# A change to a kernel

A Trainium2 kernel in raw Bass. Each change is traced through the code before it is run; then its result is given, and at the end why.

## The inputs

From the reference program:

~~~python
kernel_name = 'mk_lm_tower_d1_tok_ids1024_r4_1a863f'
~~~

The reference program's inputs, by name, type and shape:

~~~text
x: int32 [4, 512]
L0_tok_v: float32 [512, 1]
L0_tok_Wk: float32 [256, 256]
L0_tok_Wq: float32 [256, 256]
L0_tok_Wv: float32 [256, 256]
L0_attn_qkv_w: float32 [768, 256]
L0_attn_qkv_b: float32 [768]
L0_attn_out_w: float32 [256, 256]
L0_attn_out_b: float32 [256]
L0_ffn_W1: float32 [1024, 256]
L0_ffn_b1: float32 [1024]
L0_ffn_W2: float32 [256, 1024]
L0_ffn_b2: float32 [256]
L0_ffn_scale: float32 []
~~~

## The kernel

This version passes the check below. Parts that the changes do not touch are left out, as marked.

~~~python
from contextlib import ExitStack
from itertools import islice
import numpy as np
import concourse.bass as bass
from concourse import mybir
F32 = mybir.dt.float32
F32R = mybir.dt.float32r
I32 = mybir.dt.int32
ALU = mybir.AluOpType
ACT = mybir.ActivationFunctionType
AX = mybir.AxisListType
P = 128
B, T = 4, 512
D = 256
HID = 1024
HEADS, HD = 16, 16
NT = T // P
ND = D // P
NH = HID // P
GH = 4
NG = HEADS // GH
GR = GH * HD
VW = 32
MAXROW = 96
STK = MAXROW + 2
SLOTS = 3
LEAD = 24
EARLY = 3
WIDE = 44
GELUS = 4
EPS = 1e-5
PROBS = 3
RING = 2
def tower_kernel(nc, A):
    ctx = ExitStack()
    with ctx:
        def sb(name, shape, dt=F32):
            return ctx.enter_context(nc.sbuf_tensor(name, shape, dt))
        def sem(name):
            return ctx.enter_context(nc.semaphore(name))
        one_r = sb("one_r", [P, P], F32R)
        ident = one_r[:, :].bitcast(F32)
        causal = sb("causal", [P, P])
        iota_free = sb("iota_free", [P, D])
        row_id = sb("row_id", [P, ND])
        minus_half = sb("minus_half", [P, NT])
        toep = [sb(f"toep_{c}", [P, T], F32R) for c in "hl"]
        g_mat = [sb(f"g_mat_{c}", [P, ND, D], F32R) for c in "hl"]
        wvT = [sb(f"wvT_{c}", [P, ND, D], F32R) for c in "hl"]
        wqkvT = [sb(f"wqkvT_{c}", [P, ND, 3 * D], F32R) for c in "hl"]
        woT = [sb(f"woT_{c}", [P, ND, D], F32R) for c in "hl"]
        qk_bias = sb("qk_bias", [P, 4])
        v_bias = sb("v_bias", [P, D])
        out_bias = sb("out_bias", [P, D])
        b1_col = sb("b1_col", [P, NH])
        b2_row = sb("b2_row", [P, D])
        scale = sb("scale", [P, 1])
        idx_row = sb("idx_row", [P, T], I32)
        idx_col_i = sb("idx_col_i", [P, (B + 1) * NT], I32)
        idx_col = sb("idx_col", [P, (B + 1) * NT])
        onehot = sb("onehot", [P, NT, D], F32R)
        onehotT = sb("onehotT", [P, ND, T], F32R)
        pool_a = sb("pool_a", [P, 8192], F32R)
        tok = sb("tok", [P, NT, D])
        tok_n = sb("tok_n", [P, NT, D])
        qk = [sb(f"qk_{c}", [P, 4, T], F32R) for c in "hl"]
        h = sb("h", [P, NT, D])
        xn = sb("xn", [P, NT, D])
        xT = [sb(f"xT_{c}", [P, ND, T], F32R) for c in "hl"]
        stats = sb("stats", [P, NT, 6])
        mean_var = sb("mean_var", [P, NT, 2])
        var_eps = sb("var_eps", [P, NT])
        rstd = sb("rstd", [P, NT])
        shift = sb("shift", [P, NT])
        table_switch = sb("table_switch", [P, 1])
        k_stack = sb("k_stack", [P, SLOTS, GH * T], F32R)
        q_stack = sb("q_stack", [P, SLOTS, GH * T], F32R)
        v_ext = sb("v_ext", [P, NT, HEADS, VW])
        probs = sb("probs", [P, PROBS * GH * T])
        row_max = sb("row_max", [P, 2, GH * NT])
        neg_max = [sb(f"neg_max_{c}", [GH * NT, 2, P], F32R) for c in "hl"]
        attT = sb("attT", [P, T])
        inv_sum = sb("inv_sum", [P, NT, GH])
        odd_scaled = sb("odd_scaled", [P, ND, 8])
        hidT = [sb(f"hidT_{c}", [P, RING, T], F32R) for c in "hl"]
        def cut(pool, at, *shape):
            n = int(np.prod(shape))
            names = " ".join(f"d{i}" for i in range(len(shape)))
            sizes = {f"d{i}": s for i, s in enumerate(shape[1:], 1)}
            v = pool[:, at:at + n]
            return v if len(shape) == 1 else v.rearrange(f"p ({names}) -> p {names}", **sizes)
        mixT = xT
        qgT = [hidT[c][:, 0:ND, :] for c in range(2)]
        ev = cut(pool_a, 2560, NT, 2, D)
        tri = [k * T - P * (k * (k - 1) // 2) for k in range(NT)]
        att = [cut(pool_a, 0, 1280), cut(pool_a, 1280, 1280)]
        w1_now = [cut(pool_a, 0, ND, HID), cut(pool_a, 2048, ND, HID)]
        w2_now = [cut(pool_a, 4096, NH, D), cut(pool_a, 6144, NH, D)]
        probs_ring = probs[:, :].rearrange("p (s h n) -> p s h n", s=PROBS, h=GH)
        w1_full = probs[:, 2048:4096].rearrange("p (j n) -> p j n", j=ND)
        w2_full = probs[:, 4096:6144].rearrange("p (k n) -> p k n", k=NH)
        gelu = probs[:, 0:2048].rearrange("p (k n) -> p k n", k=GELUS)
        ident_made = attT[:, 0:P]
        rows = [hidT[c][:, 0, 0:D] for c in range(2)]
        wstage = probs[:, :]
        def pb(name, shape):
            return ctx.enter_context(nc.psum_tensor(name, shape, F32))
        bank = [pb(f"bank{n}", [P, T])[:, :] for n in range(8)]
        QG, EV, MIX = (0, 1, 2, 3), (0, 1, 2, 3), (0, 1)
        ATT_FIRST, TOK_FIRST = (2, 3, 0, 1), (2, 3, 0, 1)
        ATT, TOK = (4, 4, 4, 4), (7, 5, 6, 4)
        TOK_ORDER = (2, 3, 0, 1)
        TURN, QK, V = ((2, 3), (4, 5), (2, 3)), (4, 5, 2, 3), (2, 3)
        ODD, SUM, UP = 4, (0, 1, 6, 7), (2, 3, 4, 5)
        def max_bank(n):
            return (4 if n < LEAD else 3) + n % 3
        def scoresT_bank(n):
            return n % 3 if n < WIDE else (2, 0, 1, 3, 5)[(n - WIDE) % 5]
        idx_in = sem("idx_in")
        cols_in = sem("cols_in")
        small_loaded = sem("small_loaded")
        w_loaded = [sem(f"w_loaded{i}") for i in range(4)]
        consts = sem("consts")
        split_h, split_l = sem("split_h"), sem("split_l")
        g_made, g_split_h = sem("g_made"), sem("g_split_h")
        v_set, stacks_set = sem("v_set"), sem("stacks_set")
        idx_ready = sem("idx_ready")
        S = {n: sem(n) for n in (
            "onehot_made", "qg_sum", "mix_sum", "ev_sum", "qg_made", "mix_h", "mix_l", "ev_made",
            "att_sum", "att_masked", "att_h", "att_l", "tok_sum", "tok_made",
            "tok_eps", "tok_rstd", "tok_normed", "h_eps", "h_rstd", "h_normed", "h_shift", "rest_normed", "turned", "xT_h", "xT_l", "rows_h", "rows_l", "odd_turned", "odd_made",
            "qk_sum", "qk_h", "qk_l", "v_sum", "v_made",
            "scores", "reduced", "max_turned", "max_h", "max_l",
            "scoresT", "exped", "pv_done", "attT_made", "att_turned", "recip", "att_out",
            "bias_added", "proj_sum", "resid", "b2_added", "bcast",
            "w1_made", "w1_h", "w1_l", "w2_made", "w2_h", "w2_l",
            "hid_sum", "gelu_made", "hid_h", "hid_l", "hid_used", "out_made")}
        stack_in = [sem(f"stack_in{g}") for g in range(NG)]
        max_in = [sem(f"max_in{g}") for g in range(NG)]
        w1_in, w2_in = sem("w1_in"), sem("w2_in")
        h_free = sem("h_free")
        def seq_waits(eng, b, ahead=0):
            def wait(name, k):
                eng.wait_ge(S[name], b * COUNT[name] + (ahead * COUNT[name] + k))
            return wait
        COUNT = dict(
            onehot_made=6, qg_sum=4, mix_sum=2, ev_sum=4, qg_made=4, mix_h=2, mix_l=2, ev_made=4,
            att_sum=4, att_masked=4, att_h=4, att_l=4, tok_sum=4, tok_made=4,
            tok_eps=1, tok_rstd=1, tok_normed=4, h_eps=2, h_rstd=2, h_normed=1, h_shift=1, rest_normed=3, turned=6, xT_h=6, xT_l=6, rows_h=1, rows_l=1, odd_turned=1, odd_made=1,
            qk_sum=4, qk_h=4, qk_l=4, v_sum=2, v_made=4,
            scores=64, reduced=64, max_turned=4, max_h=4, max_l=4,
            scoresT=64, exped=64, pv_done=16, attT_made=4, att_turned=4, recip=4, att_out=4,
            bias_added=4, proj_sum=4, resid=4, b2_added=4, bcast=4,
            w1_made=4, w1_h=4, w1_l=4, w2_made=2, w2_h=2, w2_l=2,
            hid_sum=8, gelu_made=8, hid_h=8, hid_l=8, hid_used=8, out_made=4)
        def f32(ap):
            return ap.bitcast(F32)
        SPLITS = [(toep, 0, T, 0), (wvT, T, ND * D, 0), (wqkvT, 1024, ND * 3 * D, 1), (woT, 2560, ND * D, 1)]
        def flat(t):
            v = t[:]
            return v if len(v.shape) == 2 else v.rearrange("p a b -> p (a b)")
# ... lines 162 to 187 left out
            def k_rows(g):
                for slot, part in enumerate((0, 1, 0)):
                    sp.dma_start(f32(k_stack[HD * slot:HD * (slot + 1), g % SLOTS, :]),
                                 f32(qk[part][GR * (g % 2):GR * (g % 2 + 1), 2 + g // 2, :])).then_inc(stack_in[g], 16)
            def q_rows(g):
                for slot, part in enumerate((0, 0, 1)):
                    sp.dma_start(f32(q_stack[HD * slot:HD * (slot + 1), g % SLOTS, :]),
                                 f32(qk[part][GR * (g % 2):GR * (g % 2 + 1), g // 2, :])).then_inc(stack_in[g], 16)
            def first_stacks(wait):
                wait("qk_h", 1)
                wait("qk_l", 1)
                k_rows(0)
                wait("qk_h", 2)
                wait("qk_l", 2)
                q_rows(0)
                k_rows(1)
                q_rows(1)
# ... lines 205 to 207 left out
                def stack_max(g):
                    wait("max_h", g + 1)
                    wait("max_l", g + 1)
                    for part in range(2):
                        sp.dma_start(f32(q_stack[MAXROW + part:MAXROW + part + 1, g % SLOTS, :]),
                                     f32(neg_max[part][:, g % 2, :])).then_inc(max_in[g], 16)
# ... lines 214 to 227 left out
                wait("pv_done", NG * NT - PROBS + 1)
                sp.dma_start(w1_full, A["w1T"]).then_inc(w1_in, 16)
                wait("pv_done", NG * NT - PROBS + 2)
                sp.dma_start(w2_full, A["w2T"]).then_inc(w2_in, 16)
                if more:
                    first_stacks(seq_waits(sp, b, 1))
                for i in range(NT):
                    wait("out_made", i + 1)
                    sp.dma_start(A["out"][b, P * i:P * (i + 1), :], h[:, i, :]).then_inc(h_free, 16)
            with sp.Fori(0, B - 1) as b:
                sequence(b, True)
            sequence(B - 1, False)
            sp.wait_ge(h_free, 64 * B + 1)
        @block.gpsimd
        def _(pool):
            pool.memset(ident_made, 0.0).then_inc(consts, 1)
            pool.memset(causal[:, :], 1.0).then_inc(consts, 1)
            pool.memset(minus_half[:, :], -0.5).then_inc(consts, 1)
            pool.iota(iota_free[:, :], [[1, D]], base=0, channel_multiplier=0,
                      allow_small_or_imprecise_dtypes=True).then_inc(consts, 1)
            pool.iota(row_id[:, :], [[P, ND]], base=0, channel_multiplier=1,
                      allow_small_or_imprecise_dtypes=True).then_inc(consts, 1)
            pool.wait_ge(consts, 5)
            pool.affine_select(out=ident_made, in_=ident_made, compare_op=ALU.not_equal, fill=1.0,
                               base=0, pattern=[[-1, P]], channel_multiplier=1).then_inc(consts, 1)
            pool.affine_select(out=causal[:, :], in_=causal[:, :], compare_op=ALU.is_ge, fill=0.0,
                               base=0, pattern=[[1, P]], channel_multiplier=-1).then_inc(consts, 1)
            pool.wait_ge(consts, 6)
            pool.tensor_scalar(one_r[:, :], ident_made, 1.0, 0.0, ALU.mult, ALU.add).then_inc(consts, 1)
            for n, (dst, at, width, load) in enumerate(SPLITS):
                pool.wait_ge(w_loaded[load], 32)
                pool.tensor_scalar(flat(dst[0]), wstage[:, at:at + width], 1.0, 0.0, ALU.mult, ALU.add)\
                    .then_inc(split_h, 1)
            pool.memset(v_ext[:, :, :, HD:VW], 0.0).then_inc(v_set, 1)
            pool.wait_ge(v_set, 1)
            pool.memset(v_ext[:, :, :, HD:HD + 1], 1.0).then_inc(v_set, 1)
            pool.memset(f32(q_stack[0:MAXROW, :, :]), 0.0).then_inc(stacks_set, 1)
            pool.memset(f32(k_stack[0:STK, :, :]), 1.0).then_inc(stacks_set, 1)
            pool.wait_ge(small_loaded, 16 * 6)
            def inverse_std(wait, norm, part, first, last):
                wait(f"{norm}_eps", part + 1)
                pool.tensor_tensor(rstd[:, first:last], var_eps[:, first:last], minus_half[:, first:last], ALU.pow)\
                    .then_inc(S[f"{norm}_rstd"], 1)
            inverse_std(seq_waits(pool, 0), "tok", 0, 0, NT)
            def sequence(b, more):
                wait = seq_waits(pool, b)
                pool.wait_ge(h_free, b * 64 + 1)
                for i in range(NT):
                    wait("tok_made", i + 1)
                    pool.tensor_tensor(h[:, i, :], tok[:, i, :], out_bias[:, :], ALU.add)\
                        .then_inc(S["bias_added"], 1)
                inverse_std(wait, "h", 0, 0, 1)
                inverse_std(wait, "h", 1, 1, NT)
                for i in range(4):
                    wait("w1_h", i + 1)
                    cols = slice(D * i, D * (i + 1))
                    pool.tensor_tensor(w1_now[1][:, :, cols], w1_full[:, :, cols], f32(w1_now[0][:, :, cols]),
                                       ALU.subtract).then_inc(S["w1_l"], 1)
                if more:
                    inverse_std(seq_waits(pool, b, 1), "tok", 0, 0, NT)
                wait("h_normed", 1)
                wait("rest_normed", NT - 1)
                for i in range(NT):
                    pool.tensor_tensor(h[:, i, :], h[:, i, :], b2_row[:, :], ALU.add)\
                        .then_inc(S["b2_added"], 1)
            with pool.Fori(0, B - 1) as b:
                sequence(b, True)
            sequence(B - 1, False)
        @block.scalar
        def _(act):
            for j in range(ND):
                act.wait_ge(g_made, j + 1)
                act.activation(g_mat[0][:, j, :], bank[j][:, 0:D], ACT.Copy).then_inc(g_split_h, 1)
            def tok_operands(wait):
                for j in range(ND):
                    for part in range(2):
                        wait("qg_sum", 2 * j + part + 1)
                        act.activation(qgT[part][:, j, :], bank[QG[2 * j + part]], ACT.Copy).then_inc(S["qg_made"], 1)
                for i in range(NT):
                    wait("ev_sum", i + 1)
                    act.activation(ev[:, i, :, :], bank[EV[i]], ACT.Copy).then_inc(S["ev_made"], 1)
            def mix_high(wait, j):
                wait("mix_sum", j + 1)
                act.activation(mixT[0][:, j, :], bank[MIX[j]], ACT.Copy).then_inc(S["mix_h"], 1)
            def tok_out(wait, n, i, banks):
                wait("tok_sum", n + 1)
                act.activation(tok[:, i, :], bank[banks[i]][:, 0:D], ACT.Copy, bias=0.001)\
                    .then_inc(S["tok_made"], 1)
            def turned_high(wait, n, j):
                wait("turned", ND * n + j + 1)
                act.activation(xT[0][:, j, :], bank[TURN[n][j]], ACT.Copy).then_inc(S["xT_h"], 1)
            def qk_high(wait, n):
                f = (2, 0, 3, 1)[n]
                wait("qk_sum", n + 1)
                act.activation(qk[0][:, f, :], bank[QK[n]], ACT.Identity, bias=qk_bias[:, f:f + 1])\
                    .then_inc(S["qk_h"], 1)
            first = seq_waits(act, 0)
            tok_operands(first)
            for j in range(ND):
                mix_high(first, j)
            for i in range(NT):
                tok_out(first, i, i, TOK_FIRST)
            for j in range(ND):
                turned_high(first, 0, j)
            act.wait_ge(small_loaded, 16 * 6)
            for n in range(4):
                qk_high(first, n)
            def sequence(b, more):
                wait, wait_next = seq_waits(act, b), seq_waits(act, b, 1)
                def max_high(g):
                    wait("max_turned", g + 1)
                    act.activation(neg_max[0][:, g % 2, :], bank[7][0:GH * NT, 0:P], ACT.Copy, scale=-1.0)\
                        .then_inc(S["max_h"], 1)
                if more:
                    tok_operands(wait_next)
                max_high(0)
                if more:
                    for j in range(ND):
                        mix_high(wait_next, j)
                for s in range(NG * NT):
                    g, kb = s // NT, s % NT
                    for i in range(GH):
                        n = GH * s + i
                        wait("scoresT", n + 1)
                        if s >= PROBS and i == 0:
                            wait("pv_done", s - PROBS + 1)
                        act.activation(probs_ring[:, s % PROBS, i, :], bank[scoresT_bank(n)], ACT.Exp,
                                       scale=float(HD) ** -0.5).then_inc(S["exped"], 1)
                        if i == 1 and kb == 2 and g + 1 < NG:
                            max_high(g + 1)
                        if i == 1 and kb == 1 and g >= 1:
                            wait("pv_done", NT * g)
                            act.activation(attT[:, :], bank[6], ACT.Copy).then_inc(S["attT_made"], 1)
                turned_high(wait, 1, 0)
                wait("pv_done", NT * NG)
                act.activation(attT[:, :], bank[6], ACT.Copy).then_inc(S["attT_made"], 1)
                act.activation(table_switch[:, 0:1], minus_half[:, 0:1], ACT.Gelu)
                turned_high(wait, 1, 1)
                if more:
                    wait("bias_added", NT)
                    for n, i in enumerate(TOK_ORDER):
                        tok_out(wait_next, n, i, TOK)
                wait("h_normed", 1)
                act.activation(rows[0], xn[:, 0, :], ACT.Copy).then_inc(S["rows_h"], 1)
                wait("h_rstd", 2)
                wait("h_shift", 1)
                for i in range(1, NT):
                    act.activation(xn[:, i, :], h[:, i, :], ACT.Identity, scale=rstd[:, i:i + 1],
                                   bias=shift[:, i:i + 1]).then_inc(S["rest_normed"], 1)
                for j in range(ND):
                    turned_high(wait, 2, j)
                def w1_high(i):
                    wait("w1_made", i + 1)
                    cols = slice(D * i, D * (i + 1))
                    act.activation(w1_now[0][:, :, cols], w1_full[:, :, cols], ACT.Copy).then_inc(S["w1_h"], 1)
                w1_high(0)
                w1_high(1)
                def w2_high(j):
                    wait("w2_made", j + 1)
                    act.activation(w2_now[0][:, j::ND, :], w2_full[:, j::ND, :], ACT.Copy).then_inc(S["w2_h"], 1)
                def hidden_high(k):
                    if k >= RING:
                        wait("hid_used", k - RING + 1)
                    act.wait_ge(S["gelu_made"], b * NH + k + 1)
                    act.activation(hidT[0][:, k % RING, :], gelu[:, k % GELUS, :], ACT.Copy).then_inc(S["hid_h"], 1)
                for k in range(NH):
                    wait("hid_sum", k + 1)
                    if k >= GELUS:
                        wait("hid_l", k - GELUS + 1)
                    act.activation(gelu[:, k % GELUS, :], bank[UP[k % 4]], ACT.Gelu, bias=b1_col[:, k:k + 1])\
                        .then_inc(S["gelu_made"], 1)
                    if more and k == NH - 1:
                        for j in range(ND):
                            turned_high(wait_next, 0, j)
                    if k:
                        hidden_high(k - 1)
                    if k < ND:
                        w2_high(k)
                        w1_high(2 + k)
                hidden_high(NH - 1)
                if more:
                    for n in range(4):
                        qk_high(wait_next, n)
                        if n == 1:
                            act.activation(table_switch[:, 0:1], minus_half[:, 0:1], ACT.Exp)
            with act.Fori(0, B - 1) as b:
                sequence(b, True)
            sequence(B - 1, False)
        @block.vector
        def _(dve):
            def one_hot(step, seq):
                if step < ND:
                    dve.tensor_scalar(onehotT[:, step, :], idx_row[:, :],
                                      row_id[:, step:step + 1], None, ALU.is_equal).then_inc(S["onehot_made"], 1)
                else:
                    i = step - ND
                    dve.tensor_scalar(onehot[:, i, :], iota_free[:, :], idx_col[:, bass.ds(seq * NT + i, 1)], None,
                                      ALU.is_equal).then_inc(S["onehot_made"], 1)
            dve.wait_ge(cols_in, 16)
            dve.tensor_copy(idx_col[:, :], idx_col_i[:, :]).then_inc(idx_ready, 1)
            dve.wait_ge(idx_in, 16)
            dve.wait_ge(consts, 8)
            dve.wait_ge(idx_ready, 1)
            for step in range(6):
                one_hot(step, 0)
            def weight_low(n):
                dst, at, width, _ = SPLITS[n]
                dve.wait_ge(split_h, n + 1)
                dve.tensor_tensor(flat(dst[1]), wstage[:, at:at + width], f32(flat(dst[0])), ALU.subtract)\
                    .then_inc(split_l, 1)
            for j in range(ND):
                dve.wait_ge(g_split_h, j + 1)
                dve.tensor_tensor(g_mat[1][:, j, :], bank[j][:, 0:D], f32(g_mat[0][:, j, :]), ALU.subtract)\
                    .then_inc(split_l, 1)
            for n in (0, 1):
                weight_low(n)
            def mix_low(wait, j):
                wait("mix_h", j + 1)
                dve.tensor_tensor(mixT[1][:, j, :], bank[MIX[j]], f32(mixT[0][:, j, :]), ALU.subtract)\
                    .then_inc(S["mix_l"], 1)
            def att_split(wait, k, banks):
                wait("att_sum", k + 1)
                diag = bank[banks[k]][:, P * k:P * (k + 1)]
                dve.tensor_tensor(diag, diag, causal[:, :], ALU.mult).then_inc(S["att_masked"], 1)
                cols = slice(tri[k], tri[k] + T - P * k)
                wait("att_masked", k + 1)
                dve.tensor_copy(att[0][:, cols], bank[banks[k]][:, P * k:T]).then_inc(S["att_h"], 1)
                wait("att_h", k + 1)
                dve.tensor_tensor(att[1][:, cols], bank[banks[k]][:, P * k:T], f32(att[0][:, cols]),
                                  ALU.subtract).then_inc(S["att_l"], 1)
            def row_stats(wait, src, made, i):
                wait(made, i + 1)
                dve.bn_stats(stats[:, i, :], src[:, i, :])
            def variance(norm, first, last):
                dve.drain()
                for i in range(first, last):
                    dve.bn_aggr(mean_var[:, i, :], stats[:, i, :])
                dve.drain()
                dve.tensor_scalar(var_eps[:, first:last], mean_var[:, first:last, 1], EPS, None, ALU.add)\
                    .then_inc(S[f"{norm}_eps"], 1)
            def apply_norm(wait, dst, src, norm, part, first, last):
                wait(f"{norm}_rstd", part + 1)
                for i in range(first, last):
                    dve.tensor_scalar(dst[:, i, :], src[:, i, :], mean_var[:, i, 0:1], rstd[:, i:i + 1],
                                      ALU.subtract, ALU.mult).then_inc(S[f"{norm}_normed"], 1)
            def turned_low(wait, n, j):
                wait("xT_h", ND * n + j + 1)
                dve.tensor_tensor(xT[1][:, j, :], bank[TURN[n][j]], f32(xT[0][:, j, :]),
                                  ALU.subtract).then_inc(S["xT_l"], 1)
            def qk_low(wait, n):
                f = (2, 0, 3, 1)[n]
                wait("qk_h", n + 1)
                dve.scalar_tensor_tensor(out=qk[1][:, f, :], in0=bank[QK[n]],
                                         scalar=qk_bias[:, f:f + 1], in1=f32(qk[0][:, f, :]),
                                         op0=ALU.add, op1=ALU.subtract).then_inc(S["qk_l"], 1)
            def values(wait, i):
                wait("v_sum", i // 2 + 1)
                dve.tensor_tensor(
                    v_ext[:, i, :, 0:HD],
                    bank[V[i // 2]][:, D * (i % 2):D * (i % 2 + 1)].rearrange("p (h d) -> p h d", d=HD),
                    v_bias[:, :].rearrange("p (h d) -> p h d", d=HD), ALU.add).then_inc(S["v_made"], 1)
            def max_of(wait, n):
                g = n // (GH * NT)
                at = n % (GH * NT)
                wait("scores", n + 1)
                dve.reduce_max(row_max[:, g % 2, at:at + 1], bank[max_bank(n)], axis=AX.X)\
                    .then_inc(S["reduced"], 1)
# ... lines 495 to 520 left out
            def sequence(b, more):
                wait, wait_next = seq_waits(dve, b), seq_waits(dve, b, 1)
                def max_low(g):
                    wait("max_h", g + 1)
                    dve.scalar_tensor_tensor(out=neg_max[1][:, g % 2, :], in0=bank[7][0:GH * NT, 0:P], scalar=-1.0,
                                             in1=f32(neg_max[0][:, g % 2, :]), op0=ALU.mult, op1=ALU.subtract)\
                        .then_inc(S["max_l"], 1)
                def normalise(g):
                    wait("att_turned", g + 1)
                    o = bank[7].rearrange("p (n h w) -> p n h w", n=NT, h=GH)
                    dve.reciprocal(inv_sum[:, :, :], o[:, :, :, HD]).then_inc(S["recip"], 1)
                    wait("recip", g + 1)
                    dve.tensor_tensor(
                        xn[:, :, GR * g:GR * (g + 1)].rearrange("p n (h d) -> p n h d", h=GH), o[:, :, :, 0:HD],
                        inv_sum[:, :, :].unsqueeze(3).broadcast_to([P, NT, GH, HD]), ALU.mult)\
                        .then_inc(S["att_out"], 1)
                MG = GH * NT
                for n in range(EARLY, MG + 5):
                    max_of(wait, n)
                    if n == MG + 1:
                        max_low(0)
                    if more and n >= MG + 3:
                        mix_low(wait_next, n - MG - 3)
                for n in range(MG + 5, NG * MG):
                    max_of(wait, n)
                    if n % MG == 2 and n > 2 * MG:
                        max_low(n // MG - 1)
                    if n == 3 * MG - 1:
# ... lines 549 to 579 left out
                def w1_fold(i):
                    wait("bcast", i // 2 + 1)
                    for j in range(ND):
                        last = dve.scalar_tensor_tensor(
                            out=w1_full[:, j, D * i:D * (i + 1)], in0=bank[6 + i // 2][:, D * (i % 2):D * (i % 2 + 1)],
                            scalar=odd_scaled[:, j, i:i + 1], in1=w1_full[:, j, D * i:D * (i + 1)],
                            op0=ALU.mult, op1=ALU.add)
                    last.then_inc(S["w1_made"], 1)
                def w2_fold(j):
                    for i in range(4):
                        wait("bcast", 2 + i // 2 + 1)
                        last = dve.scalar_tensor_tensor(
                            out=w2_full[:, j::ND, 64 * i:64 * (i + 1)],
                            in0=bank[i // 2][:, D * (i % 2):D * (i % 2 + 1)].rearrange("p (q r) -> p r q", r=4),
                            scalar=odd_scaled[:, j, 4 + i:5 + i], in1=w2_full[:, j::ND, 64 * i:64 * (i + 1)],
                            op0=ALU.mult, op1=ALU.add)
                    last.then_inc(S["w2_made"], 1)
                def w2_low(j):
                    wait("w2_h", j + 1)
                    dve.tensor_tensor(w2_now[1][:, j::ND, :], w2_full[:, j::ND, :], f32(w2_now[0][:, j::ND, :]),
                                      ALU.subtract).then_inc(S["w2_l"], 1)
# ... lines 601 to 612 left out
                for k in range(NH):
                    if k == 1:
                        w2_low(1)
                    if more and k == 3:
                        wait_next("tok_made", NT)
                        for i in range(NT):
                            dve.bn_stats(stats[:, i, :], tok[:, i, :])
                        variance("tok", 0, NT)
                    if more and k == 4:
                        apply_norm(wait_next, tok_n, tok, "tok", 0, 0, NT)
                    if more and k >= 5:
                        one_hot(2 * (k - 5), b + 2)
                        one_hot(2 * (k - 5) + 1, b + 2)
                    if more and k == NH - 2:
                        for j in range(ND):
                            turned_low(wait_next, 0, j)
# ... lines 629 to 652 left out
        def _(pe):
            def split_product(out, lhs, rhs, inner):
                passes = [(k, a, c) for k in range(inner) for a, c in ((0, 0), (0, 1), (1, 0))]
                for n, (k, a, c) in enumerate(passes):
                    last = pe.matmul(out, lhs(a, k), rhs(c, k), start=(n == 0), stop=(n == len(passes) - 1))
                return last
# ... lines 659 to 666 left out
            def qg_product(j, part):
                for k in range(ND):
                    last = pe.matmul(bank[QG[2 * j + part]], g_mat[part][:, k, P * j:P * (j + 1)],
                                     onehotT[:, k, :], start=(k == 0), stop=(k == ND - 1))
                last.then_inc(S["qg_sum"], 1)
            def mix_product(wait, j):
                wait("ev_made", j + 1)
                for part in range(2):
                    for k in range(NT):
                        last = pe.matmul(bank[MIX[j]][:, P * k:T], onehot[:, k, P * j:P * (j + 1)],
                                         toep[part][:, 0:T - P * k], start=(part == 0 and k == 0),
                                         stop=(part == 1 and k == NT - 1))
                last.then_inc(S["mix_sum"], 1)
            def ev_product(wait, i):
                wait("qg_made", i + 1)
                for part in range(2):
                    for k in range(ND):
                        last = pe.matmul(bank[EV[i]][:, D * part:D * (part + 1)],
                                         onehotT[:, k, P * i:P * (i + 1)], wvT[part][:, k, :],
                                         start=(k == 0), stop=(k == ND - 1))
                last.then_inc(S["ev_sum"], 1)
            def att_product(wait, k, banks):
                wait("mix_l", ND)
                split_product(bank[banks[k]][:, P * k:T], lambda a, j: mixT[a][:, j, P * k:P * (k + 1)],
                              lambda c, j: qgT[c][:, j, P * k:T], ND).then_inc(S["att_sum"], 1)
            def tok_product(wait, i, banks):
                wait("att_l", i + 1)
                split_product(bank[banks[i]][:, 0:D],
                              lambda a, k: att[a][:, tri[k] + P * (i - k):tri[k] + P * (i - k + 1)],
                              lambda c, k: ev[:, k, c, :], i + 1).then_inc(S["tok_sum"], 1)
# ... lines 697 to 702 left out
                    qg_product(j, part)
            for i in range(NT):
                ev_product(first, i)
            for j in range(ND):
                mix_product(first, j)
            first("ev_made", NT)
            for k in range(NT):
                att_product(first, k, ATT_FIRST)
            for i in range(NT):
                tok_product(first, i, TOK_FIRST)
            def turn(n, src, j, wait_block=None):
                for i in range(NT):
                    if wait_block:
                        wait_block(i)
                    last = pe.transpose(bank[TURN[n][j]][:, P * i:P * (i + 1)],
                                        src[:, i, P * j:P * (j + 1)], ident[:, :])
                last.then_inc(S["turned"], 1)
            def value_products():
                for i in range(NT):
                    last = split_product(bank[V[i // 2]][:, D * (i % 2):D * (i % 2 + 1)],
                                         lambda a, k: xT[a][:, k, P * i:P * (i + 1)],
                                         lambda c, k: wqkvT[c][:, k, 2 * D:3 * D], ND)
                    if i % 2:
                        last.then_inc(S["v_sum"], 1)
            def qk_product(wait, n):
                f = (2, 0, 3, 1)[n]
                if n >= 2:
                    wait("v_made", 2 * n - 2)
                split_product(bank[QK[n]], lambda a, k: wqkvT[a][:, k, P * f:P * (f + 1)],
                              lambda c, k: xT[c][:, k, :], ND).then_inc(S["qk_sum"], 1)
            def scores_for_max(b, ahead, n):
                g, hd, i = n // (GH * NT), n // NT % GH, n % NT
                if n >= 3:
                    seq_waits(pe, b, ahead)("reduced", n - 2)
                if n % (GH * NT) == 0:
                    pe.wait_ge(stack_in[g], b * 96 + (ahead * 96 + 96))
                at = T * hd
                pe.matmul(bank[max_bank(n)], q_stack[0:80, g % SLOTS, at + P * i:at + P * (i + 1)],
                          k_stack[0:80, g % SLOTS, at:at + T], start=True, stop=True).then_inc(S["scores"], 1)
            first("tok_normed", NT)
            for j in range(ND):
                turn(0, tok_n, j)
            pe.wait_ge(split_l, ND + 3)
            pe.wait_ge(v_set, 2)
            first("xT_h", ND)
            first("xT_l", ND)
            for n in (0, 1):
                qk_product(first, n)
            value_products()
            for n in range(EARLY):
                if n < 2:
                    qk_product(first, 2 + n)
                scores_for_max(0, 0, n)
            pe.wait_ge(split_l, ND + len(SPLITS))
            def sequence(b, more):
                wait, wait_next = seq_waits(pe, b), seq_waits(pe, b, 1)
                def turn_max(g):
                    wait("reduced", GH * NT * (g + 1))
                    if g == 1:
                        wait("max_l", 1)
                    elif g >= 2:
                        wait("att_out", g - 1)
                    pe.transpose(bank[7][0:GH * NT, 0:P], row_max[:, g % 2, :], ident[:, :])\
                        .then_inc(S["max_turned"], 1)
                def scoresT_block(s, i):
                    g, kb, n = s // NT, s % NT, GH * s + i
                    if kb == 0 and i == 0:
                        pe.wait_ge(max_in[g], b * 32 + 32)
                    if n >= 3:
                        wait("exped", n - 2 if n < WIDE + 3 else n - 4)
                    if n == WIDE:
                        wait("reduced", NG * MG)
                    pe.matmul(bank[scoresT_bank(n)], k_stack[0:STK, g % SLOTS, T * i + P * kb:T * i + P * (kb + 1)],
                              q_stack[0:STK, g % SLOTS, T * i:T * (i + 1)], start=True, stop=True)\
                        .then_inc(S["scoresT"], 1)
                def weigh_values(s):
                    g, kb = s // NT, s % NT
                    if s == 0:
                        wait("reduced", LEAD)
                    wait("exped", GH * (s + 1))
                    if kb == 0 and g >= 1:
                        wait("attT_made", g)
                    for i in range(GH):
                        last = pe.matmul(bank[6][VW * i:VW * (i + 1), :], v_ext[:, kb, GH * g + i, :],
                                         probs_ring[:, s % PROBS, i, :], start=(kb == 0), stop=(kb == NT - 1))
                    last.then_inc(S["pv_done"], 1)
                def turn_out(g):
                    wait("attT_made", g + 1)
                    if g + 1 < NG:
                        wait("max_l", g + 2)
                    else:
                        wait("att_out", g)
                    for i in range(NT):
                        last = pe.transpose(bank[7][:, P * i:P * (i + 1)], attT[:, P * i:P * (i + 1)], ident[:, :])
                    last.then_inc(S["att_turned"], 1)
                MG = GH * NT
                left = iter(range(EARLY, NG * MG))
                def more_scores(count):
                    for n in islice(left, count):
                        scores_for_max(b, 0, n)
                if more:
                    wait_next("onehot_made", 6)
                    for j in range(ND):
                        for part in range(2):
                            if j:
                                wait("qk_l", 3 + part)
                            qg_product(j, part)
                            more_scores(1)
                    for i in range(NT):
                        ev_product(wait_next, i)
                        more_scores(2)
                    more_scores(MG + 1 - 15)
                    turn_max(0)
                    more_scores(2)
                    for j in range(ND):
                        mix_product(wait_next, j)
                        more_scores(1)
                    more_scores(LEAD - MG - 5)
                    wait_next("mix_l", ND)
                    wait_next("ev_made", NT)
                else:
                    wait("qk_l", 4)
                    more_scores(MG + 1 - EARLY)
                    turn_max(0)
                    more_scores(LEAD - MG - 1)
                for s in range(NG * NT):
                    g, kb = s // NT, s % NT
                    for i in range(GH):
                        scoresT_block(s, i)
                        more_scores(1)
                        if s >= 12 and i == 2:
                            weigh_values(s - 1)
                        if i == 1 and kb == 2 and g + 1 < NG:
                            turn_max(g + 1)
                        if more and i == 1 and s >= 10 and s - 10 < NT:
                            if s == 10:
                                wait("reduced", NG * MG)
                            else:
                                wait_next("att_l", s - 10)
                            att_product(wait_next, s - 10, ATT)
                    if kb == 1 and g >= 1:
                        turn_out(g - 1)
                    if 0 < s < 12:
                        weigh_values(s - 1)
                    if s == 14:
                        wait("att_out", 2)
                        if more:
                            wait_next("att_l", NT)
                        turn(1, xn, 0)
                weigh_values(NG * NT - 1)
                def project(k, i):
                    for n, (a, c) in enumerate(((0, 0), (0, 1), (1, 0))):
                        last = pe.matmul(bank[i][:, 0:D], xT[a][:, k, P * i:P * (i + 1)], woT[c][:, k, :],
                                         start=(k == 0 and n == 0), stop=(k == ND - 1 and n == 2))
                    return last
                wait("xT_h", ND + 1)
                wait("xT_l", ND + 1)
                for i in range(NT):
                    project(0, i)
                turn_out(NG - 1)
                if more:
                    tok_product(wait_next, 2, TOK)
                wait("att_out", NG)
                turn(1, xn, 1)
                if more:
                    tok_product(wait_next, 3, TOK)
                wait("xT_h", 2 * ND)
                wait("xT_l", 2 * ND)
                for i in range(NT):
                    project(1, i).then_inc(S["proj_sum"], 1)
                if more:
                    for i in (0, 1):
                        tok_product(wait_next, i, TOK)
                    wait_next("tok_made", NT)
                wait("h_normed", 1)
                for j in range(ND):
                    last = pe.transpose(bank[ODD][:, P * j:P * (j + 1)], xn[:, 0, P * j:P * (j + 1)], ident[:, :])
                last.then_inc(S["odd_turned"], 1)
                def broadcast(n):
                    for i in range(2):
                        token = 2 * (2 * n + i) + 1
                        for part in range(2):
                            last = pe.matmul(bank[(6, 7, 0, 1)[n]][:, D * i:D * (i + 1)],
                                             one_r[:, token:token + 1].broadcast_to([P, P]), rows[part],
                                             start=(part == 0), stop=(part == 1))
                    last.then_inc(S["bcast"], 1)
                wait("rows_h", 1)
                wait("rows_l", 1)
                broadcast(0)
                turn(2, xn, 0, lambda i: i and wait("rest_normed", i))
                turn(2, xn, 1)
                broadcast(1)
                broadcast(2)
                broadcast(3)
                wait("xT_h", 3 * ND)
                wait("xT_l", 3 * ND)
                def up(k):
                    if k % 2 == 0:
                        wait("w1_h", k // 2 + 1)
                        wait("w1_l", k // 2 + 1)
                    if k >= 4:
                        wait("gelu_made", k - 3)
                    split_product(bank[UP[k % 4]], lambda a, j: w1_now[a][:, j, P * k:P * (k + 1)],
                                  lambda c, j: xT[c][:, j, :], ND).then_inc(S["hid_sum"], 1)
                AHEAD = 4
                for k in range(AHEAD):
                    up(k)
                for k in range(NH):
                    if k < ND:
                        wait("w2_h", k + 1)
                        wait("w2_l", k + 1)
                    if k == 0:
                        wait("w1_made", 4)
                        wait("w2_made", ND)
                    wait("hid_h", k + 1)
                    wait("hid_l", k + 1)
                    for i in range(NT):
                        for n, (a, c) in enumerate(((0, 0), (0, 1), (1, 0))):
                            last = pe.matmul(bank[SUM[i]][:, 0:D],
                                             hidT[a][:, k % RING, P * i:P * (i + 1)], w2_now[c][:, k, :],
                                             start=(k == 0 and n == 0), stop=(k == NH - 1 and n == 2))
                    last.then_inc(S["hid_used"], 1)
                    if k + AHEAD < NH:
                        up(k + AHEAD)
                    if more and k == 3:
                        wait_next("tok_normed", NT)
                        wait("gelu_made", 6)
                        for j in range(ND):
                            turn(0, tok_n, j)
                    if more and k == 5:
                        wait("gelu_made", NH)
                        wait_next("xT_h", ND)
                        wait_next("xT_l", ND)
                        for n in (0, 1):
                            qk_product(wait_next, n)
                    if more and k == 6:
                        value_products()
                if more:
                    for n in range(EARLY):
                        if n < 2:
                            qk_product(wait_next, 2 + n)
                        if n == 2:
                            wait("out_made", NT)
                        scores_for_max(b, 1, n)
            with pe.Fori(0, B - 1) as b:
                sequence(b, True)
            sequence(B - 1, False)
def _layouts(x, tok_v, tok_Wk, tok_Wq, tok_Wv, qkv_w, qkv_b, out_w, out_b, W1, b1, W2, b2, scale):
    idx = np.concatenate([np.asarray(x), np.asarray(x)[:1]])
    qkv_w, qkv_b = np.asarray(qkv_w), np.asarray(qkv_b)
    order = [part * D + (g * GH + hd) * HD + d
             for part in range(2) for g in range(NG) for d in range(HD) for hd in range(GH)]
    rows = np.concatenate([qkv_w[order], qkv_w[2 * D:]])
    return {
        "idx": idx,
        "idx_cols": idx.reshape(B + 1, NT, P)[:, :, ::-1].transpose(2, 0, 1).reshape(P, (B + 1) * NT),
        "v_pad": np.concatenate([np.zeros(P - 1, np.float32), np.asarray(tok_v)[:, 0]]),
        "wq": np.asarray(tok_Wq), "wk": np.asarray(tok_Wk), "wvT": np.asarray(tok_Wv).T,
        "wqkvT": rows.T,
        "qk_bias": qkv_b[order].reshape(4, P).T, "v_bias": qkv_b[2 * D:],
        "woT": np.asarray(out_w).T, "out_bias": np.asarray(out_b),
        "w1T": np.asarray(W1).T.reshape(ND, P, HID).transpose(1, 0, 2), "b1_col": np.asarray(b1).reshape(NH, P).T,
        "w2T": np.asarray(W2).T.reshape(NH, P, D).transpose(1, 0, 2), "b2": np.asarray(b2), "scale": np.asarray(scale).reshape(1),
    }
def kernel(**inputs):
    import concourse.bacc as _bacc
    from concourse.bass_utils import run_bass_kernel_spmd as _run
    names = ["x", "L0_tok_v", "L0_tok_Wk", "L0_tok_Wq", "L0_tok_Wv", "L0_attn_qkv_w", "L0_attn_qkv_b",
             "L0_attn_out_w", "L0_attn_out_b", "L0_ffn_W1", "L0_ffn_b1", "L0_ffn_W2", "L0_ffn_b2", "L0_ffn_scale"]
    laid = _layouts(*(inputs[n] for n in names))
    nc = _bacc.Bacc("TRN2", target_bir_lowering=False, num_devices=1)
    arrays, A = {}, {}
    for name, a in laid.items():
        a = np.ascontiguousarray(a)
        arrays[f"in_{name}_dram"] = a
        A[name] = nc.dram_tensor(f"in_{name}_dram", a.shape, mybir.dt.from_np(a.dtype), kind="ExternalInput").ap()
    A["out"] = nc.dram_tensor("out_dram", (B, T, D), F32, kind="ExternalOutput").ap()
# ... lines 980 to 983 left out
~~~

## The check

Each version is built for the chip and then run in the instruction-level simulator with its race detector on. The run must end, and the outputs must be finite and agree with the reference within bounds. A version can fail by a data race, a semaphore race, a deadlock, NaN or inf, wrong values, a read of memory that it has not written, or a refusal by the build. The simulator fills memory that was never written with NaN and refuses most reads of bytes that still belong to an earlier tile.

## Change 1, to the kernel above

~~~diff
--- before.py
+++ after.py
@@ -24,7 +24,7 @@
 MAXROW = 96
 STK = MAXROW + 2
 SLOTS = 3
-LEAD = 24
+LEAD = 26
 EARLY = 3
 WIDE = 44
 GELUS = 4
~~~

### Trace

1. There is one hunk. `LEAD = 24` becomes `LEAD = 26`. It changes `max_bank(n)`, which picks PSUM banks 4, 5, 6 below LEAD and 3, 4, 5 from LEAD on. It also changes `wait("reduced", LEAD)` in `weigh_values(0)`, and the counts `more_scores(LEAD - MG - 5)` and `more_scores(LEAD - MG - 1)`. The semaphores concerned are `scores` and `reduced`. No shape, SBUF buffer or semaphore total changes.

2. Do the counts of scores issued still add up? With `more`, `EARLY` gives 3, the qg loop 4 and the ev loop 8, making 15. Then `MG + 1 - 15` is 2, making 17; then 2, making 19; the mix loop gives 2, making 21; and `LEAD - MG - 5` is now 5, making 26. In the last sequence, 3 + 14 + 9 is also 26. The `left` iterator has 38 scores remaining, and the `more_scores(1)` call after each of the 64 `scoresT_block` calls drains them; `islice` stops quietly at the end. `scores=64` and `reduced=64` still hold.

3. Does issuing indices 24 and 25 earlier create a cycle? Index 25 waits `wait("reduced", n - 2)`, that is 23. DVE reaches index 22 after `max_low(0)` at 17 and `mix_low` at 19 and 20. These need `max_turned` and `mix_sum`, whose PE instructions stand before the five extra scores in the queue. ACT issues `max_high(0)` and then `mix_high`, with no dependence on the later scores. No cycle appears in the printed lines.

4. Is bank 6 released before P·V uses it? Below 26, bank 6 serves n % 3 == 2, so its last user is n = 23. `weigh_values(0)` waits for 26 reductions, which covers index 23. This point closes.

5. Is each max bank reduced before its next writer? The only guard on the writer is `if n >= 3: seq_waits(pe, b, ahead)("reduced", n - 2)`, which proves indices 0 to n - 3 reduced. It therefore needs each bank's previous user to be at least three scores back. The banks around the switch are:
 - Before the change: n = 21, 22, 23 use 4, 5, 6; n = 24, 25, 26 use 3, 4, 5. Bank 4 is reused after four scores (21 to 25), and bank 5 after four (22 to 26). Both are covered.
 - After the change: n = 23 uses 6, n = 24 uses 4 + 0 = 4, n = 25 uses 4 + 1 = 5, n = 26 uses 3 + 2 = 5, n = 27 uses 3, n = 28 uses 4.
 Indices 25 and 26 now share bank 5 at a distance of one.

6. Does anything else order the matmul of n = 26 behind the reduction of n = 25? Matmul 26 waits for `reduced` of 24 within the sequence, which proves indices 0 to 23 only. DVE's `max_of` for 25 waits for `scores` of 26, then reads `bank[5]` and makes `reduced` 26. Matmul 26 needs neither that count nor a later one.

7. Between them PE executes `scoresT_block(0, 0)`, which waits `max_in[0]`. That DMA waits for `max_h` and `max_l` of group 0, and `max_low(0)` is issued on DVE right after n = 17, before the reductions of 18 to 25. It proves nothing about 25. The waits `mix_l` ND and `ev_made` NT before the loop reach DVE only as far as n = 20. `wait("reduced", LEAD)` comes in `weigh_values(0)`, after all of s = 0 and the first block of s = 1, so it is too late. The edge is absent.

8. Consequently the matmul with `start=True` can overwrite the full 512 columns of bank 5 while DVE has yet to read, or is reading, score 25. When index 23 finishes reducing, reductions 24 and 25 are both outstanding and PE may go. The Trainium skill's PSUM page states that a TensorE write and a VectorE read of one bank and quadrant are not arbitrated and raise a collision. This occurs in every sequence, including the last.

9. Other reuse: n = 27 takes bank 3, whose earlier ev or qg use is closed by `ev_made`. Index 28 takes bank 4 after 24, and `reduced` 26 covers it. From 29 the period is three and the guard holds. A maximum lost here is only a softmax shift, so finite, nearly right values could follow; the unordered access is met earlier.

10. The forecast is a data race on bank 5 between the matmul of score 26 and `reduce_max` of score 25. The missing order is visible in printed lines and independent of the omitted ones, since PE's waits between the two matmuls are all shown. Deadlock and semaphore faults were not found.

Verdict before the run: it fails with a data race (chance of passing: 3 in 100).

### Result

The version failed with a data race.

~~~text
PsumBankConflict: PSUM bank conflict (core 0): PE WRITE(bank5) and the earlier DVE READ(bank5) both use PSUM bank 5, partitions 0-31, and nothing orders them: the earlier instruction is DVE instruction #85 and engine PE is only synchronized with DVE instructions through #83.
Prior Instruction I-1363 : DVE TensorReduce wait:S[scores]>=R[DVE_tmp_1360] out=[dt.float32@row_max_set+25:[[32, 128], [1, 1]]] in=[dt.float32@bank5_set:[[512, 128], [1, 512]]] op=AluOpType.max axis=AxisListType.X  update:S[reduced]++1
Current Instruction I-2455 :  PE Matmult wait:S[reduced]>=R[PE_tmp_2452] out=[dt.float32@bank5_set:[[512, 128], [1, 512]]] in=[dt.float32r@k_stack_set+3072:[[6144, 80], [1, 512]], dt.float32r@q_stack_set+3328:[[6144, 80], [1, 128]]] start_tensor_calc=True stop_tensor_calc=True tile_size=(128, 128) tile_position=(0, 0)  update:S[scores]++1
~~~

## Trying a fix

Steps 5 to 8 found it: `row_max_set+25` is the reduction of score 25, and operands `+3072`, `+3328` belong to matmul 26, both on `bank5`; PE is synchronized through #83, not #85. The post-switch rotation must start at bank 3 from `LEAD`, as `scoresT_bank` counts from `WIDE`.

~~~diff
--- before.py
+++ after.py
@@ -114,5 +114,5 @@
         ODD, SUM, UP = 4, (0, 1, 6, 7), (2, 3, 4, 5)
         def max_bank(n):
-            return (4 if n < LEAD else 3) + n % 3
+            return 4 + n % 3 if n < LEAD else 3 + (n - LEAD) % 3
         def scoresT_bank(n):
             return n % 3 if n < WIDE else (2, 0, 1, 3, 5)[(n - WIDE) % 5]
~~~

Scores 23 to 28 now use banks 6, 4, 5, 3, 4, 5, so banks 4 and 5 are reused after three scores, which the `reduced` wait of n - 2 covers. Bank 3 is free by `ev_made` or `qk_l`, and bank 6 by `LEAD` reductions. The remaining risk is that scores run two further ahead: score 48 waits for `stack_in[3]` after block 22, and its left-out loads likely wait only for group 0. A pass is likely. Chance of passing: 88 in 100.

The patched version passed the check.

The pass confirms that `3 + (n - LEAD) % 3` closes the conflict with `LEAD = 26` kept; it was not run on a chip. The patch cures the fault, adds no wait and gives up nothing of the change. The forecast's word on the loads behind `stack_in[3]` was a guess at left-out lines. The formula still depends on `LEAD`: 25 would put scores 24 and 26 on bank 4, two apart, so that constant would need another mend.

## Why change 1 failed

The deciding rule comes from the code: `("reduced", n - 2)` covers a bank only if its previous user is at least three scores back. With `LEAD = 24`, banks 4 and 5 were reused after four scores at the switch, and bank 3 first served score 24.

A chip would be exposed too: the PSUM page says such an overlap raises `PSUM_COLLISION` and mostly gives the reader wrong data. How the two overlap on a chip was not run.

The trace in hindsight. Step 5 decided it, and steps 6 and 7 hold in finding that no other wait supplies the edge.

Step 7 has one slip: `wait("reduced", LEAD)` is placed "after all of s = 0 and the first block of s = 1". For s below 12 `weigh_values(s - 1)` runs after the inner loop, so all four blocks of s = 1 come first. The wait is still too late.

Step 2's totals recount correctly at 26 in both kinds of sequence, with 38 left. Step 3 looked for a cycle in the printed lines only; the patched version issues the scores in the same order and ran to its end, so none is there.

Step 10 overstates one point: the missing order is not wholly independent of the left-out lines. The `max_in[0]` wait of step 7 depends on where SP calls `stack_max`, and that call is left out; the message settles that it adds no edge.

To carry over. When a constant switches a rotating bank formula, list the banks for the indices on both sides of the switch, and check that each reuse distance is at least what the writer's wait covers (here three scores), or that some other wait orders the reuse.
